# A change to a kernel

A Trainium2 kernel in raw Bass. Each change is traced through the code before it is run; then its result is given, and at the end why.

## The inputs

From the reference program:

~~~python
kernel_name = 'mk_seq_preln_d1_jaxref_r8_1aa4ef'
_drawn_inputs = setup_inputs
def setup_inputs(seed: int=0):
    np.random.seed(seed)
    _w = jnp.asarray
    def _L0_attn_setup():
        import jax, jax.numpy as jnp
        import numpy as np
        B, S, D = (2, 256, 256)
        N_HEADS, N_KV_HEADS = (16, 4)
        HEAD_DIM = D // N_HEADS
        def _apply_rope(xh, positions):
            Dh = xh.shape[-1]
            half = Dh // 2
            freqs = 1.0 / 10000.0 ** (jnp.arange(half, dtype=jnp.float32) / half)
            angles = positions[:, None].astype(jnp.float32) * freqs[None, :]
            cos, sin = (jnp.cos(angles), jnp.sin(angles))
            xp = xh.reshape(*xh.shape[:-1], half, 2)
            x0, x1 = (xp[..., 0], xp[..., 1])
            r0 = x0 * cos - x1 * sin
            r1 = x0 * sin + x1 * cos
            return jnp.stack([r0, r1], axis=-1).reshape(xh.shape)
        key = jax.random.key(seed)
        ks = jax.random.split(key, 5)
        x = jax.random.normal(ks[0], (B, S, D), dtype=jnp.float32)
        W_q = jax.random.normal(ks[1], (D, D), dtype=jnp.float32) * 0.02
        W_k = jax.random.normal(ks[2], (D, N_KV_HEADS * HEAD_DIM), dtype=jnp.float32) * 0.02
        W_v = jax.random.normal(ks[3], (D, N_KV_HEADS * HEAD_DIM), dtype=jnp.float32) * 0.02
        W_o = jax.random.normal(ks[4], (D, D), dtype=jnp.float32) * 0.02
        return {'x': x, 'W_q': W_q, 'W_k': W_k, 'W_v': W_v, 'W_o': W_o}
    _L0_attn_in = _L0_attn_setup()
    def _L0_ffn_setup():
        import jax, jax.numpy as jnp
        import numpy as np
        D_MODEL = 256
        HIDDEN = int(2 * D_MODEL * 4 / 3)
        def ternary_quant(w):
            s = jnp.mean(jnp.abs(w))
            q = jnp.clip(jnp.round(w / s), -1.0, 1.0) * s
            return w + jax.lax.stop_gradient(q - w)
        key = jax.random.key(seed)
        k0, k1, k2, k3 = jax.random.split(key, 4)
        x = jax.random.normal(k0, (4, 512, D_MODEL), dtype=jnp.float32)
        std_in = 1.0 / np.sqrt(D_MODEL)
        std_h = 1.0 / np.sqrt(HIDDEN)
        w1 = jax.random.uniform(k1, (HIDDEN, D_MODEL), jnp.float32, -std_in, std_in)
        w3 = jax.random.uniform(k2, (HIDDEN, D_MODEL), jnp.float32, -std_in, std_in)
        w2 = jax.random.uniform(k3, (D_MODEL, HIDDEN), jnp.float32, -std_h, std_h)
        return {'x': x, 'w1': w1, 'w3': w3, 'w2': w2}
    _L0_ffn_in = _L0_ffn_setup()
    _d = {'L0_attn_x': _L0_attn_in['x'], 'L0_attn_W_q': _L0_attn_in['W_q'], 'L0_attn_W_k': _L0_attn_in['W_k'], 'L0_attn_W_v': _L0_attn_in['W_v'], 'L0_attn_W_o': _L0_attn_in['W_o'], 'L0_ffn_w1': _L0_ffn_in['w1'], 'L0_ffn_w3': _L0_ffn_in['w3'], 'L0_ffn_w2': _L0_ffn_in['w2']}
    _x0 = _d['L0_attn_x']
    _d['L0_attn_x'] = jax.random.normal(jax.random.fold_in(jax.random.key(seed), 1), (4, 256, 256), dtype=_x0.dtype)
    del _x0
    return _d
def setup_inputs(seed=0):
    import zlib
    import numpy as np
    out = dict(_drawn_inputs(seed))
    spreads = {}
    factors = {'L0_attn_W_q': 8.0,
     'L0_attn_W_k': 8.0,
     'L0_attn_W_v': 8.0,
     'L0_attn_W_o': 8.0,
     'L0_ffn_w1': 6.838,
     'L0_ffn_w3': 6.662,
     'L0_ffn_w2': 6.673}
    for name, (base, spread) in spreads.items():
        noise = np.random.default_rng([zlib.crc32(name.encode()), seed]).standard_normal(out[name].shape)
        drawn = base * np.exp(spread * noise) if base else spread * noise
        out[name] = jnp.asarray(drawn.astype(out[name].dtype))
    for name, factor in factors.items():
        out[name] = (out[name] * factor).astype(out[name].dtype)
    return out
~~~

## The kernel

This version passes the check below. Parts that the changes do not touch are left out, as marked.

~~~python
from contextlib import ExitStack
import numpy as np
import concourse.bass as bass
from concourse import mybir
F32 = mybir.dt.float32
BF16 = mybir.dt.bfloat16
F16 = mybir.dt.float16
ALU = mybir.AluOpType
ACT = mybir.ActivationFunctionType
AX = mybir.AxisListType
P = 128
NB, S, D = 4, 256, 256
NT = NB * S // P
HD, NKV, REP = 16, 4, 4
NH = NKV * REP
NQK = NH + NKV
QKV = D + 2 * NKV * HD
KC = D // P
HID = int(2 * D * 4 / 3)
CH = 6
HC = 114
HP = CH * HC
LAST = HID - (CH - 1) * HC
# ... lines 24 to 31 stand in the diff
    ctx = ExitStack()
    with ctx:
        def sb(name, shape, dt=F32):
            return ctx.enter_context(nc.sbuf_tensor(name, shape, dt))
        def sem(name):
            return ctx.enter_context(nc.semaphore(name))
        x_sb = sb("x_sb", [P, NT, D])
        x1 = sb("x1", [P, NT, D])
        wqkv_sb = sb("wqkv_sb", [P, KC, QKV])
        wo_sb = sb("wo_sb", [P, KC, D])
        cst = sb("cst", [P, P + 4 * HD])
        id32 = cst[:, 0:P]
        cos = cst[:, P:P + 2 * HD].rearrange("p (q d) -> p q d", q=2)
        sin = cst[:, P + 2 * HD:P + 4 * HD].rearrange("p (q d) -> p q d", q=2)
        idb = sb("idb", [P, P], BF16)
        idh = sb("idh", [P, P], F16)
        ones = sb("ones", [P, P])
# ... lines 49 to 52 left out
        hn = sb("hn", [P, NT, D])
# ... lines 54 to 70 left out
        oT = sb("oT", [P, 2, KC, P])
        st2 = sb("st2", [P, NT, 6])
        mv2 = sb("mv2", [P, NT, 2])
        rs2 = sb("rs2", [P, NT, 2])
        h2 = sb("h2", [P, 2, D])
        h2T = sb("h2T", [P, 2, KC, NB * S], F16)
        w1n = sb("w1n", [HC, CH, D])
        w3n = sb("w3n", [HC, CH, D])
# ... lines 79 to 84 stand in the diff
        thr = sb("thr", [P, 3])
        nthr = sb("nthr", [P, 3])
        sgate = sb("sgate", [P, 1])
        sout = sb("sout", [P, 2])
# ... lines 89 to 99 stand in the diff
        in_x = [sem(f"in_x{b}") for b in range(NB)]
# ... lines 101 to 107 stand in the diff
        p0k_ready, p1k_ready = sem("p0k_ready"), sem("p1k_ready")
        p0_ready, r1_ready, p1_ready, parts_ready = sem("p0_ready"), sem("r1_ready"), sem("p1_ready"), sem("parts_ready")
        stack_psum, stack_act, stack_dve = sem("stack_psum"), sem("stack_act"), sem("stack_dve")
        max_psum, max_done, nms_ready = sem("max_psum"), sem("max_done"), sem("nms_ready")
        nmT_psum, nmT_ready, mrows = sem("nmT_psum"), sem("nmT_ready"), sem("mrows")
        score_psum, exp_done, pv_done = sem("score_psum"), sem("exp_done"), sem("pv_done")
        ot_ready, o_psum, on_ready = sem("ot_ready"), sem("o_psum"), sem("on_ready")
        oT_psum, oT_ready, wo_psum, x1_ready = sem("oT_psum"), sem("oT_ready"), sem("wo_psum"), sem("x1_ready")
# ... lines 116 to 124 stand in the diff
            def load_x(b):
                sp.dma_start(x_sb[:, 2 * b:2 * b + 2, :],
                             x[b].rearrange("(t p) d -> p t d", p=P)).then_inc(in_x[b], 16)
            load_x(0)
            sp.dma_start(cst[:, :], consts).then_inc(in_cst, 16)
            for i, w in enumerate(wqkv):
                n0 = (0, D, D + NKV * HD)[i]
                sp.dma_start(wqkv_sb[:, :, n0:n0 + w.shape[1]],
# ... lines 133 to 137 left out
            for i, (w, wn) in enumerate(((w1, w1n), (w3, w3n))):
                sp.dma_start(wn[:, 0:CH - 1, :],
                             w[0:(CH - 1) * HC, :].rearrange("(c p) d -> p c d", p=HC)).then_inc(in_w[i], 16)
                sp.dma_start(wn[0:LAST, CH - 1, :], w[(CH - 1) * HC:HID, :]).then_inc(in_w[i], 16)
            sp.dma_start(w2n[:, :, 0:HID], w2.rearrange("(k p) h -> p k h", p=P)).then_inc(in_w[2], 16)
            def max_rows(b):
                sp.wait_ge(nmT_ready, b + 1)
                for m in range(MROW):
                    sp.dma_start(qs[SLOT + m:SLOT + m + 1, b % 2, :, :],
# ... lines 147 to 157 stand in the diff
                                              (vst[:, :, :, HD:HD + 1], 1.0),
                                              (ks[SLOT:SLOT + MROW, :, :, :], 1.0), (ones[:, :], 1.0))):
                nc.gpsimd.memset(dst, value).then_inc(pool_init, 1)
                pool.wait_ge(pool_init, n + 1)
            steps = [0]
            def chain(ins):
                steps[0] += 1
                ins.then_inc(pool_step, 1)
                pool.wait_ge(pool_step, steps[0])
# ... lines 167 to 173 left out
            def rsqrt2(b):
                pool.wait_ge(var2, b + 1)
                rsqrt(rs2, mv2, b).then_inc(rstd2, 1)
            def split(t):
# ... lines 178 to 187 left out
                nc.gpsimd.tensor_tensor(heads(r1), heads(rq), part[:, i, :, 1, :], ALU.subtract).then_inc(r1_ready, 1)
# ... lines 189 to 192 left out
                nc.gpsimd.tensor_tensor(k[:, :, 2, :], heads(r1)[:, NH:NQK], k[:, :, 4, :], ALU.subtract
                                        ).then_inc(parts_ready, 1)
# ... lines 195 to 200 stand in the diff
            split(1)
            rsqrt1(2)
# ... lines 203 to 205 left out
            for b in range(NB):
                if b >= 1:
                    rsqrt2(b - 1)
# ... lines 209 to 215 stand in the diff
            nc.scalar.activation(idb[:, :], id32, ACT.Copy).then_inc(idents, 1)
            nc.scalar.activation(idh[:, :], id32, ACT.Copy).then_inc(idents, 1)
            def evac_hT(t):
                act.wait_ge(hT_psum, t + 1)
                nc.scalar.activation(hT[:, t % 2].rearrange("p k n -> p (k n)"), bank(2 + t % 2, D), ACT.Copy).then_inc(hT_ready, 1)
# ... lines 221 to 233 left out
            def split1(t):
                act.wait_ge(r1_ready, t + 1)
                src = r1[:, t % 4, 0:NH * HD].rearrange("p (h d) -> p h d", d=HD).unsqueeze(2)
                nc.scalar.activation(part[:, t % 4, 0:NH, 3:5, :], src.broadcast_to([P, NH, 2, HD]),
                                     ACT.Copy).then_inc(p1_ready, 1)
            def evac_q(b, i):
                act.wait_ge(stack_psum, 5 * b + i + 1)
                half, qt = i % 2, i // 2
                nc.scalar.activation(qs[0:SLOT, b % 2, 8 * half:8 * half + 8, qt * P:(qt + 1) * P],
                                     ps[0:SLOT, i, :].bitcast(BF16).rearrange("p (h n) -> p h n", n=P),
# ... lines 244 to 250 stand in the diff
                    act.wait_ge(o_psum, 2 * b)
                nc.scalar.activation(ot[:, 2 * half:2 * half + 2, :].rearrange("p k s -> p (k s)"),
                                     bank(6), ACT.Copy).then_inc(ot_ready, 1)
            def exps(b, v):
# ... lines 255 to 258 left out
                src = ps[:, 2 * (n % 2):2 * (n % 2) + 2, :].rearrange("p a s -> p (a s)")
                nc.scalar.activation(pt[:, n % 3].rearrange("p r s -> p (r s)"), src, ACT.Exp,
                                     scale=float(HD) ** -0.5).then_inc(exp_done, 1)
            def split_h2(b, qt):
# ... lines 263 to 283 stand in the diff
                evac_v(t)
                split0(t)
# ... lines 286 to 297 left out
            for b in range(NB):
                t = 2 * b + 4
                if t < NT:
                    evac_hT(t)
                    evac_hT(t + 1)
# ... lines 303 to 310 stand in the diff
                        if v == 1:
                            evac_v(t + 1)
# ... lines 313 to 316 left out
                            split0(t + 1)
                        if v == 5:
# ... lines 319 to 371 stand in the diff
                ins.then_inc(dve_step, 1)
                dve.wait_ge(dve_step, steps[0])
            def stats(src, st, mv, b, signal):
                for qt in range(2):
                    ins = nc.vector.bn_stats(st[:, 2 * b + qt, :], src[:, 2 * b + qt, :])
                    ins.then_inc(dve_step, 1)
                    steps[0] += 1
                dve.wait_ge(dve_step, steps[0])
                for qt in range(2):
                    last = nc.vector.bn_aggr(mv[:, 2 * b + qt, :], st[:, 2 * b + qt, :])
# ... lines 382 to 436 left out
            def normalise(b, qt):
# ... lines 438 to 440 left out
                o = bank(qt).rearrange("p (k r c) -> p k r c", k=NKV, r=REP)
                rd = rden[:, qt].rearrange("p (k r) -> p k r", k=NKV)
                chain(nc.vector.reciprocal(rd, o[:, :, :, HD]))
                nc.vector.tensor_tensor(on[:, qt].rearrange("p r k d -> p k r d"), o[:, :, :, 0:HD],
                                        rd.unsqueeze(3).broadcast_to([P, NKV, REP, HD]),
                                        ALU.mult).then_inc(on_ready, 1)
# ... lines 447 to 453 stand in the diff
                    t = 2 * b + qt
                    if b >= 1:
                        dve.wait_ge(h2T_psum, t - 1)
                    nc.vector.tensor_scalar(h2[:, qt, :], x1[:, t, :], mv2[:, t, 0:1], rs2[:, t, 1:2],
                                            ALU.subtract, ALU.mult).then_inc(h2_ready, 1)
            def split_h2(b, qt):
# ... lines 460 to 470 stand in the diff
                norm1(b)
            rope(0)
            rope(1)
            for b in range(2, NB):
                dve.wait_ge(in_x[b], 16)
                stats(x_sb, st1, mv1, b, var1)
# ... lines 477 to 491 left out
            for b in range(NB):
# ... lines 493 to 495 left out
                    normalise(b - 1, 1)
# ... lines 497 to 502 stand in the diff
                    layer_norm2_stats(b - 1)
                for v in range(8):
                    if b + 1 < NB:
                        row_max(b + 1, 2 * v)
# ... lines 507 to 516 stand in the diff
                    evac_q(b + 2, 1)
                    evac_q(b + 2, 3)
# ... lines 519 to 578 stand in the diff
                pe.wait_ge(normed1, t + 1)
# ... lines 580 to 583 left out
                for k in range(KC):
                    last = nc.tensor.transpose(bank(2 + t % 2)[:, k * P:(k + 1) * P], hn[:, t, k * P:(k + 1) * P], id32)
                last.then_inc(hT_psum, 1)
# ... lines 587 to 609 left out
            def stack_k(b):
# ... lines 611 to 616 left out
                last.then_inc(stack_psum, 1)
            def max_scores(b, w):
                qt, kv, rp = w // 8, (w // 2) % 4, w % 2
                n = 16 * b + w
                if w == 0:
                    pe.wait_ge(stack_act, 2 * b + 2)
                    pe.wait_ge(stack_dve, 3 * b + 3)
                if w == 0 and b >= 1:
# ... lines 625 to 630 stand in the diff
                    last = nc.tensor.matmul(bank(4 + w % 2)[:, r * S:(r + 1) * S],
                                            qs[0:SLOT, b % 2, (2 * rp + r) * NKV + kv, qt * P:(qt + 1) * P],
                                            ks[0:SLOT, b % 2, kv, :], start=True, stop=True)
                last.then_inc(max_psum, 1)
            def scores(b, v):
                n, kv, kt = 8 * b + v, v // 2, v % 2
                if v == 0:
                    pe.wait_ge(mrows, 16 * MROW * (b + 1))
                    pe.wait_ge(pool_init, 4)
                if v == 0:
                    pe.wait_ge(stack_act, 2 * min(b + 2, NB))
                    pe.wait_ge(stack_dve, 3 * min(b + 2, NB) - 1)
# ... lines 643 to 648 stand in the diff
                    last = nc.tensor.matmul(bank(2 * (n % 2) + h), ks[0:SLOT + MROW, b % 2, kv, kt * P:(kt + 1) * P],
                                            qs[0:SLOT + MROW, b % 2, 2 * h * NKV + kv:(2 * h + 1) * NKV + kv + 1:NKV, :],
                                            start=True, stop=True)
                last.then_inc(score_psum, 1)
            def pv(b, v):
                n, kv, kt = 8 * b + v, v // 2, v % 2
                pe.wait_ge(exp_done, n + 1)
                if v == 0:
# ... lines 657 to 662 stand in the diff
                    last = nc.tensor.matmul(ps[VW * r:VW * (r + 1), 6, (kv % 2) * S:(kv % 2 + 1) * S],
                                            vst[:, 2 * b + kt, kv, :], pt[:, n % 3, r, :],
                                            start=(kt == 0), stop=(kt == 1))
                last.then_inc(pv_done, 1)
            def tr_max(b):
                pe.wait_ge(nms_ready, b + 1)
                dst = ps[0:MROW * NH, 5, 0:S // 2].bitcast(BF16)
                for qt in range(2):
                    last = nc.tensor.transpose(dst[:, qt * P:(qt + 1) * P], nms[:, qt].rearrange("p m h -> p (m h)"), idb[:, :])
                last.then_inc(nmT_psum, 1)
            def tr_o(b, qt):
                if qt == 0:
                    pe.wait_ge(ot_ready, 2 * b + 2)
                    pe.wait_ge(stack_act, 2 * min(b + 3, NB))
                    pe.wait_ge(stack_dve, 3 * min(b + 3, NB) - 1)
                for kv in range(NKV):
                    last = nc.tensor.transpose(bank(qt)[:, kv * P:(kv + 1) * P], ot[:, kv, qt * P:(qt + 1) * P], id32)
                last.then_inc(o_psum, 1)
            def tr_on(b, qt):
                pe.wait_ge(on_ready, 2 * b + qt + 1)
                if b + 1 < NB:
                    pe.wait_ge(max_done, 16 * (b + 2))
# ... lines 685 to 705 stand in the diff
            project(1)
# ... lines 707 to 725 left out
            for b in range(NB):
# ... lines 727 to 730 left out
                if t < NT:
                    pe.wait_ge(stack_act, 2 * (b + 2))
                    pe.wait_ge(stack_dve, 3 * (b + 2) - 1)
# ... lines 734 to 738 left out
                if t < NT:
                    if b >= 1:
# ... lines 741 to 746 stand in the diff
                for v in range(8):
                    scores(b, v)
# ... lines 749 to 765 stand in the diff
                    for i in range(4):
                        stack_q(b + 2, i)
                    if b >= 1:
                        pe.wait_ge(h2lo, 2 * b)
                    else:
                        pe.wait_ge(v_ready, 6)
# ... lines 772 to 844 stand in the diff
    freq = (np.float32(1.0) / np.float32(10000.0) ** (np.arange(half, dtype=np.float32) / np.float32(half))).astype(np.float32)
    ang = np.arange(S, dtype=np.float32)[:, None] * freq[None, :]
    c, s = np.cos(ang).astype(np.float32), np.sin(ang).astype(np.float32)
    cos = np.repeat(c, 2, axis=1)
    sin = np.stack([-s, s], axis=-1).reshape(S, HD)
# ... lines 850 to 864 left out
~~~

## The check

Each version is built for the chip and then run in the instruction-level simulator with its race detector on. The run must end, and the outputs must be finite and agree with the reference within bounds. A version can fail by a data race, a semaphore race, a deadlock, NaN or inf, wrong values, a read of memory that it has not written, or a refusal by the build. The simulator fills memory that was never written with NaN and refuses most reads of bytes that still belong to an earlier tile.

## Change 1, to the kernel above

~~~diff
--- before.py
+++ after.py
@@ -24,8 +24,8 @@
 SLOT = 6 * HD
 MROW = 3
 EPS = 1e-5
-GT = 512
-NG = NB * S // GT
+UPS = (1, 2, 1, 2, 1, 2, 1, 2)
+NU = NB * CH
 W3SHIFT = 2.0 ** -6
 VW = 32
 def build(nc, x, wqkv, wo, w1, w3, w2, consts, out):
@@ -79,6 +79,7 @@
         w2n = sb("w2n", [P, KC, HP])
         tern = sb("tern", [P, 3, CH * D], F16)
         tpos = sb("tpos", [P, CH * D], F16)
+        tneg = sb("tneg", [P, CH * D], F16)
         wabs = sb("wabs", [P, CH * D], BF16)
         wsum = sb("wsum", [P, 3])
         scl = sb("scl", [P, 3])
@@ -89,11 +90,11 @@
         w1T = sb("w1T", [P, KC, HP], F16)
         w3T = sb("w3T", [P, KC, HP], F16)
         w2T = sb("w2T", [HC, CH, D], F16)
-        u = sb("u", [HC, 2, GT])
-        uv = sb("uv", [HC, 2, GT])
-        g = sb("g", [HC, 2, GT])
-        gT = sb("gT", [HC, 2, CH, GT], F16)
-        y = sb("y", [P, 2, D])
+        u = sb("u", [HC, 3, S])
+        uv = sb("uv", [HC, 3, S])
+        g = sb("g", [HC, 3, S])
+        gT = sb("gT", [HC, 2, NU, S], F16)
+        y = hn
         ps = ctx.enter_context(nc.psum_tensor("ps", [P, 8, 512], F32))
         def bank(i, n=512):
             return ps[:, i, 0:n]
@@ -101,7 +102,7 @@
         in_cst, in_wqkv, in_wo = sem("in_cst"), sem("in_wqkv"), sem("in_wo")
         in_w = [sem(f"in_w{i}") for i in range(3)]
         pool_init, dve_pad, idents = sem("pool_init"), sem("dve_pad"), sem("idents")
-        dve_step, pool_step, act_step = sem("dve_step"), sem("pool_step"), sem("act_step")
+        dve_step, pool_step = sem("dve_step"), sem("pool_step")
         var1, rstd1, normed1 = sem("var1"), sem("rstd1"), sem("normed1")
         hT_psum, hT_ready, qkv_psum = sem("hT_psum"), sem("hT_ready"), sem("qkv_psum")
         rope_prod, v_ready, roped = sem("rope_prod"), sem("v_ready"), sem("roped")
@@ -116,9 +117,19 @@
         var2, rstd2, h2_ready, h2T_psum = sem("var2"), sem("rstd2"), sem("h2_ready"), sem("h2T_psum")
         h2hi, h2lo = sem("h2hi"), sem("h2lo")
         wsum_ready, wtot_psum, scale_ready, tern_ready = sem("wsum_ready"), sem("wtot_psum"), sem("scale_ready"), sem("tern_ready")
-        wT_psum, wT_ready = sem("wT_psum"), sem("wT_ready")
+        wT_psum, wT_act, wT_dve = sem("wT_psum"), sem("wT_act"), sem("wT_dve")
         up_psum, tanh_done, g_ready, ghi, glo = sem("up_psum"), sem("tanh_done"), sem("g_ready"), sem("ghi"), sem("glo")
-        down_psum, y_ready, stored = sem("down_psum"), sem("y_ready"), [sem(f"stored{i}") for i in range(2)]
+        down_psum, y_ready, stored = sem("down_psum"), sem("y_ready"), sem("stored")
+        def proj_bank(b, qt):
+            return bank((6, 3)[qt] if b == NB - 1 else 4 + qt, D)
+        def up_bank(n):
+            return 4 + n % 2 if n < NU - CH else (4, 5, 1)[n % 3]
+        def down_bank(t):
+            return bank((7, 2, 7)[t // 2])[:, (t % 2) * D:(t % 2 + 1) * D] if t < NT - 2 else bank((2, 3)[t % 2], D)
+        def h2_bank(b, qt):
+            return bank(qt if b == NB - 1 else 7, D).rearrange("p (k n) -> p k n", k=KC)
+        def first_unit(v):
+            return sum(UPS[:v])
         block = ctx.enter_context(nc.Block())
         @block.sync
         def _(sp):
@@ -147,11 +158,13 @@
                                  nmT[m * NH:(m + 1) * NH, b % 2, :]).then_inc(mrows, 16)
             for b in range(NB):
                 max_rows(b)
-            for t in range(NT):
-                sp.wait_ge(y_ready, t + 1)
-                sp.dma_start(out[t // 2, (t % 2) * P:(t % 2 + 1) * P, :], y[:, t % 2, :]).then_inc(stored[t % 2], 16)
-            for i in range(2):
-                sp.wait_ge(stored[i], 16 * (NT // 2))
+            for b in range(NB - 1):
+                sp.wait_ge(y_ready, b + 1)
+                sp.dma_start(out[b].rearrange("(t p) d -> p t d", p=P), y[:, 2 * b:2 * b + 2, :]).then_inc(stored, 16)
+            for qt in range(2):
+                sp.wait_ge(y_ready, NB + qt)
+                sp.dma_start(out[NB - 1, qt * P:(qt + 1) * P, :], y[:, NT - 2 + qt, :]).then_inc(stored, 16)
+            sp.wait_ge(stored, 16 * (NB + 1))
         @block.gpsimd
         def _(pool):
             for n, (dst, value) in enumerate(((mhalf[:, :], -0.5), (vst[:, :, :, :], 0.0),
@@ -195,6 +208,20 @@
                 pool.wait_ge(p1_ready, t + 1)
                 nc.gpsimd.tensor_tensor(q[:, :, 5, :], heads(r1)[:, 0:NH], q[:, :, 4, :], ALU.subtract
                                         ).then_inc(parts_ready, 1)
+            def ternary(i):
+                if i == 0:
+                    pool.wait_ge(scale_ready, 3)
+                n, m = (HC, CH * D) if i < 2 else (P, KC * HP)
+                src = (w1n, w3n, w2n)[i][:, :, :].rearrange("p c d -> p (c d)")
+                chain(nc.gpsimd.tensor_scalar(tpos[0:n, 0:m], src, thr[0:n, i:i + 1], None, ALU.is_gt))
+                chain(nc.gpsimd.tensor_scalar(tneg[0:n, 0:m], src, nthr[0:n, i:i + 1], None, ALU.is_lt))
+                nc.gpsimd.tensor_tensor(tern[0:n, i, 0:m], tneg[0:n, 0:m], tpos[0:n, 0:m],
+                                        ALU.subtract).then_inc(tern_ready, 1)
+                pool.wait_ge(tern_ready, i + 1)
+            def gate_lo(n):
+                pool.wait_ge(ghi, n + 1)
+                nc.gpsimd.tensor_tensor(gT[:, 1, n, :], g[:, n % 3, :], gT[:, 0, n, :],
+                                        ALU.subtract).then_inc(glo, 1)
             rsqrt1(0)
             rsqrt1(1)
             split(0)
@@ -209,7 +236,12 @@
                 if b + 2 < NB:
                     split(2 * b + 4)
                     split(2 * b + 5)
-            rsqrt2(NB - 1)
+                if b < 3:
+                    ternary(b)
+            for n in range(NU):
+                if n == 2 * CH + 3:
+                    rsqrt2(NB - 1)
+                gate_lo(n)
         @block.scalar
         def _(act):
             act.wait_ge(in_cst, 16)
@@ -244,7 +276,7 @@
                                      ACT.Copy).then_inc(stack_act, 1)
             def evac_oT(b, qt):
                 act.wait_ge(oT_psum, 2 * b + qt + 1)
-                nc.scalar.activation(oT[:, qt].rearrange("p k n -> p (k n)"), bank(4 + qt, D), ACT.Copy).then_inc(oT_ready, 1)
+                nc.scalar.activation(oT[:, qt].rearrange("p k n -> p (k n)"), proj_bank(b, qt), ACT.Copy).then_inc(oT_ready, 1)
             def evac_ot(b, half):
                 act.wait_ge(pv_done, 8 * b + 4 * half + 4)
                 if b >= 1 and half == 0:
@@ -263,21 +295,35 @@
                 t = 2 * b + qt
                 act.wait_ge(h2T_psum, t + 1)
                 nc.scalar.activation(h2T[:, 0, :, t * P:(t + 1) * P],
-                                     bank(7, D).rearrange("p (k n) -> p k n", k=KC), ACT.Copy).then_inc(h2hi, 1)
+                                     h2_bank(b, qt), ACT.Copy).then_inc(h2hi, 1)
             def weight_sums():
                 for i, wn in enumerate((w1n, w3n, w2n)):
                     n = HC if i < 2 else P
                     act.wait_ge(in_w[i], 32 if i < 2 else 16)
                     if i == 0:
-                        act.wait_ge(dve_pad, 5)
+                        act.wait_ge(dve_pad, 4)
                     else:
-                        act.wait_ge(act_step, i)
+                        act.wait_ge(wsum_ready, i)
                     src = wn[:, :, :].rearrange("p c d -> p (c d)")
                     m = src.shape[1]
                     nc.scalar.activation(wabs[0:n, 0:m], src, ACT.Abs,
-                                         accum_out=wsum[0:n, i:i + 1]).then_inc(act_step, 1)
-                act.wait_ge(act_step, 3)
-                nc.scalar.activation(idh[:, :], idb[:, :], ACT.Copy).then_inc(wsum_ready, 1)
+                                         accum_out=wsum[0:n, i:i + 1]).then_inc(wsum_ready, 1)
+            def evac_wT(w):
+                for k in range(KC):
+                    act.wait_ge(wT_psum, 2 * w + k + 1)
+                    nc.scalar.activation((w1T, w3T)[w][:, k, :], bank(6 + k).bitcast(F16)[:, 0:HP], ACT.Copy,
+                                         scale=1.0 if w == 0 else W3SHIFT).then_inc(wT_act, 1)
+            def tanh(n):
+                act.wait_ge(up_psum, n + 1)
+                if n == 0:
+                    act.wait_ge(scale_ready, 4)
+                if n >= 3:
+                    act.wait_ge(g_ready, n - 2)
+                nc.scalar.activation(u[:, n % 3, :], ps[0:HC, up_bank(n), 0:S], ACT.Tanh,
+                                     scale=sgate[0:HC, :]).then_inc(tanh_done, 1)
+            def gate_hi(n):
+                act.wait_ge(g_ready, n + 1)
+                nc.scalar.activation(gT[:, 0, n, :], g[:, n % 3, :], ACT.Copy).then_inc(ghi, 1)
             evac_hT(0)
             evac_hT(1)
             for t in range(2):
@@ -303,8 +349,15 @@
                 if b >= 1:
                     evac_oT(b - 1, 0)
                     evac_oT(b - 1, 1)
+                if b >= 2:
+                    evac_wT(b - 2)
                 for v in range(8):
                     exps(b, v)
+                    if b == NB - 1:
+                        for n in range(first_unit(v), first_unit(v + 1)):
+                            if n >= 1:
+                                gate_hi(n - 1)
+                            tanh(n)
                     if t < NT:
                         if v == 0:
                             evac_v(t)
@@ -319,53 +372,36 @@
                             split1(t + 1)
                     if v == 4:
                         evac_ot(b, 0)
-                    if b >= 1 and v == 5:
+                    if b >= 1 and v == (3 if b == NB - 1 else 5):
                         split_h2(b - 1, 0)
-                    if b >= 1 and v == 7:
+                    if b >= 1 and v == (5 if b == NB - 1 else 7):
                         split_h2(b - 1, 1)
                 evac_ot(b, 1)
                 if b + 2 < NB:
                     evac_q(b + 2, 0)
                     evac_q(b + 2, 2)
-            evac_oT(NB - 1, 0)
-            evac_oT(NB - 1, 1)
-            for i in range(6):
-                act.wait_ge(wT_psum, i + 1)
-                k = i % 2
-                if i < 4:
-                    dst = (w1T, w3T)[i // 2][:, k, :]
-                    src = bank(4 + k).bitcast(F16)[:, 0:HP]
-                    nc.scalar.activation(dst, src, ACT.Copy, scale=1.0 if i < 2 else W3SHIFT).then_inc(wT_ready, 1)
-                else:
-                    dst = w2T[:, :, k * P:(k + 1) * P]
-                    src = ps[0:HC, 4 + k, :].bitcast(F16)[:, 0:CH * P].rearrange("p (c n) -> p c n", c=CH)
-                    nc.scalar.activation(dst, src, ACT.Copy).then_inc(wT_ready, 1)
-            split_h2(NB - 1, 0)
-            split_h2(NB - 1, 1)
-            for gi in range(NG):
-                for c in range(CH + 1):
-                    n = gi * CH + c
-                    if c < CH:
-                        act.wait_ge(up_psum, n + 1)
-                        if n == 0:
-                            act.wait_ge(scale_ready, 2)
-                        if n >= 2:
-                            act.wait_ge(g_ready, n - 1)
-                        nc.scalar.activation(u[:, n % 2, :], ps[0:HC, 2 * (n % 2), :], ACT.Tanh,
-                                             scale=sgate[0:HC, :]).then_inc(tanh_done, 1)
-                    if c >= 1:
-                        m = n - 1
-                        act.wait_ge(g_ready, m + 1)
-                        if gi >= 1:
-                            act.wait_ge(down_psum, 4 * gi)
-                        nc.scalar.activation(gT[:, 0, c - 1, :], g[:, m % 2, :], ACT.Copy).then_inc(ghi, 1)
+            b, n = NB - 1, 2 * CH
+            gate_hi(n - 1)
+            tanh(n)
+            evac_oT(b, 0)
+            evac_oT(b, 1)
+            gate_hi(n)
+            for i in range(1, 4):
+                tanh(n + i)
+                gate_hi(n + i)
+            split_h2(b, 0)
+            split_h2(b, 1)
+            tanh(n + 4)
+            for n in range(2 * CH + 5, NU):
+                tanh(n)
+                gate_hi(n - 1)
+            gate_hi(NU - 1)
         @block.vector
         def _(dve):
             nc.vector.memset(w1n[96:HC, CH - 1, :], 0.0).then_inc(dve_pad, 1)
             nc.vector.memset(w3n[96:HC, CH - 1, :], 0.0).then_inc(dve_pad, 1)
             nc.vector.memset(w2n[:, :, HID:HP], 0.0).then_inc(dve_pad, 1)
             nc.vector.memset(wsum[:, :], 0.0).then_inc(dve_pad, 1)
-            nc.vector.memset(scl[:, :], 0.0).then_inc(dve_pad, 1)
             steps = [0]
             def chain(ins):
                 steps[0] += 1
@@ -447,7 +483,7 @@
             def residual(b, qt):
                 t = 2 * b + qt
                 dve.wait_ge(wo_psum, t + 1)
-                nc.vector.tensor_tensor(x1[:, t, :], x_sb[:, t, :], bank(4 + qt, D), ALU.add).then_inc(x1_ready, 1)
+                nc.vector.tensor_tensor(x1[:, t, :], x_sb[:, t, :], proj_bank(b, qt), ALU.add).then_inc(x1_ready, 1)
             def norm2(b):
                 dve.wait_ge(rstd2, b + 1)
                 for qt in range(2):
@@ -460,11 +496,42 @@
                 t = 2 * b + qt
                 dve.wait_ge(h2hi, t + 1)
                 sl = slice(t * P, (t + 1) * P)
-                nc.vector.tensor_tensor(h2T[:, 1, :, sl], bank(7, D).rearrange("p (k n) -> p k n", k=KC),
+                nc.vector.tensor_tensor(h2T[:, 1, :, sl], h2_bank(b, qt),
                                         h2T[:, 0, :, sl], ALU.subtract).then_inc(h2lo, 1)
             def layer_norm2_stats(b):
                 dve.wait_ge(x1_ready, 2 * b + 2)
                 stats(x1, st2, mv2, b, var2)
+            def scales():
+                dve.wait_ge(wtot_psum, 1)
+                nc.vector.tensor_scalar(scl[:, :], bank(4, 3), 1.0 / (HID * D), None, ALU.mult).then_inc(scale_ready, 1)
+                dve.wait_ge(scale_ready, 1)
+                nc.vector.tensor_scalar(thr[:, :], scl[:, :], 0.5, None, ALU.mult).then_inc(scale_ready, 1)
+                nc.vector.tensor_scalar(nthr[:, :], scl[:, :], -0.5, None, ALU.mult).then_inc(scale_ready, 1)
+                nc.vector.tensor_scalar(sgate[:, :], scl[:, 0:1], -0.5, None, ALU.mult).then_inc(scale_ready, 1)
+                chain(nc.vector.tensor_tensor(sout[:, 0:1], scl[:, 0:1], scl[:, 1:2], ALU.mult))
+                chain(nc.vector.scalar_tensor_tensor(sout[:, 1:2], sout[:, 0:1], -0.5 / W3SHIFT, scl[:, 2:3],
+                                                     ALU.mult, ALU.mult))
+            def evac_w2T():
+                for k in range(KC):
+                    dve.wait_ge(wT_psum, 4 + k + 1)
+                    nc.vector.tensor_copy(w2T[:, :, k * P:(k + 1) * P],
+                                          ps[0:HC, 2 + k, :].bitcast(F16)[:, 0:CH * P].rearrange("p (c n) -> p c n", c=CH)
+                                          ).then_inc(wT_dve, 1)
+            def gate(n):
+                yb = ps[0:HC, up_bank(n), :]
+                dve.wait_ge(tanh_done, n + 1)
+                if n >= 3:
+                    dve.wait_ge(glo, n - 2)
+                chain(nc.vector.scalar_tensor_tensor(uv[:, n % 3, :], u[:, n % 3, :], 1.0, yb[:, 0:S],
+                                                     ALU.add, ALU.mult))
+                nc.vector.tensor_tensor(g[:, n % 3, :], uv[:, n % 3, :], yb[:, S:2 * S], ALU.mult).then_inc(g_ready, 1)
+            def output(n):
+                dve.wait_ge(down_psum, n + 1)
+                t = 2 * n if n < NB - 1 else NB - 1 + n
+                e = t + 2 if n < NB - 1 else t + 1
+                src = ps[:, (7, 2, 7, 2, 3)[n], 0:(e - t) * D].rearrange("p (t d) -> p t d", d=D)
+                nc.vector.scalar_tensor_tensor(y[:, t:e, :], src, sout[:, 1:2], x1[:, t:e, :],
+                                               ALU.mult, ALU.add).then_inc(y_ready, 1)
             for b in range(2):
                 dve.wait_ge(in_x[b], 16)
                 stats(x_sb, st1, mv1, b, var1)
@@ -497,6 +564,10 @@
                 if t < NT:
                     rope(t)
                     rope(t + 1)
+                if b == 0:
+                    scales()
+                if b == NB - 1:
+                    evac_w2T()
                 if b >= 1:
                     residual(b - 1, 0)
                     residual(b - 1, 1)
@@ -507,10 +578,13 @@
                         row_max(b + 1, 2 * v + 1)
                     if b >= 1 and v == 0:
                         norm2(b - 1)
-                    if b >= 1 and v == 6:
+                    if b >= 1 and v == (3 if b == NB - 1 else 6):
                         split_h2(b - 1, 0)
-                    if b >= 1 and v == 7:
+                    if b >= 1 and v == (5 if b == NB - 1 else 7):
                         split_h2(b - 1, 1)
+                    if b == NB - 1:
+                        for n in range(first_unit(v), first_unit(v + 1)):
+                            gate(n)
                 if b + 1 < NB:
                     split_max(b + 1)
                 if b + 2 < NB:
@@ -519,60 +593,27 @@
                     evac_k(b + 2)
                 if b + 1 < NB:
                     evac_max(b + 1)
-                if b == NB - 1:
-                    dve.wait_ge(wtot_psum, 1)
-                    chain(nc.vector.tensor_scalar(scl[:, :], bank(4, 3), 1.0 / (HID * D), None, ALU.mult))
-                    nc.vector.tensor_scalar(thr[:, :], scl[:, :], 0.5, None, ALU.mult)
-                    nc.vector.tensor_scalar(nthr[:, :], scl[:, :], -0.5, None, ALU.mult)
-                    nc.vector.tensor_scalar(sgate[:, :], scl[:, 0:1], -0.5, None, ALU.mult).then_inc(scale_ready, 1)
-                    chain(nc.vector.tensor_tensor(sout[:, 0:1], scl[:, 0:1], scl[:, 1:2], ALU.mult))
-                    nc.vector.scalar_tensor_tensor(sout[:, 1:2], sout[:, 0:1], -0.5 / W3SHIFT, scl[:, 2:3],
-                                                   ALU.mult, ALU.mult).then_inc(scale_ready, 1)
-                    for i, wn in enumerate((w1n, w3n, w2n)):
-                        n = HC if i < 2 else P
-                        src = wn[:, :, :].rearrange("p c d -> p (c d)")
-                        m = src.shape[1]
-                        chain(nc.vector.tensor_scalar(tpos[0:n, 0:m], src, thr[0:n, i:i + 1], None, ALU.is_gt))
-                        nc.vector.scalar_tensor_tensor(tern[0:n, i, 0:m], src, nthr[0:n, i:i + 1], tpos[0:n, 0:m],
-                                                       ALU.is_lt, ALU.subtract).then_inc(tern_ready, 1)
-                        dve.wait_ge(tern_ready, i + 1)
-            b = NB - 1
+            b, n = NB - 1, 2 * CH
             normalise(b, 0)
             normalise(b, 1)
+            output(0)
+            gate(n)
+            gate(n + 1)
             residual(b, 0)
             residual(b, 1)
             layer_norm2_stats(b)
+            gate(n + 2)
             norm2(b)
+            gate(n + 3)
+            output(1)
             split_h2(b, 0)
             split_h2(b, 1)
-            def gate(n):
-                yb = 2 * (n % 2)
-                dve.wait_ge(tanh_done, n + 1)
-                if n >= 2:
-                    dve.wait_ge(glo, n - 1)
-                chain(nc.vector.scalar_tensor_tensor(uv[:, n % 2, :], u[:, n % 2, :], 1.0, ps[0:HC, yb, :],
-                                                     ALU.add, ALU.mult))
-                nc.vector.tensor_tensor(g[:, n % 2, :], uv[:, n % 2, :], ps[0:HC, yb + 1, :],
-                                        ALU.mult).then_inc(g_ready, 1)
-            def gate_lo(n):
-                gi, c = n // CH, n % CH
-                dve.wait_ge(ghi, n + 1)
-                nc.vector.tensor_tensor(gT[:, 1, c, :], g[:, n % 2, :], gT[:, 0, c, :],
-                                        ALU.subtract).then_inc(glo, 1)
-            for gi in range(NG):
-                for c in range(CH + 1):
-                    n = gi * CH + c
-                    if c < CH:
-                        gate(n)
-                    if c >= 1:
-                        gate_lo(n - 1)
-                for j in range(GT // P):
-                    t = gi * (GT // P) + j
-                    dve.wait_ge(down_psum, t + 1)
-                    if t >= 2:
-                        dve.wait_ge(stored[t % 2], 16 * (t // 2))
-                    nc.vector.scalar_tensor_tensor(y[:, t % 2, :], bank(6 + t % 2, D), sout[:, 1:2], x1[:, t, :],
-                                                   ALU.mult, ALU.add).then_inc(y_ready, 1)
+            for n in range(2 * CH + 4, NU):
+                gate(n)
+                if n == NU - 3:
+                    output(2)
+            output(3)
+            output(4)
         @block.tensor
         def _(pe):
             def tr_h(t):
@@ -625,6 +666,8 @@
                     pe.wait_ge(nmT_ready, b)
                 if w == 0 and b >= 2:
                     pe.wait_ge(x1_ready, 2 * (b - 1))
+                if n == 16:
+                    pe.wait_ge(scale_ready, 1)
                 if n >= 2:
                     pe.wait_ge(max_done, n - 1)
                 for r in range(2):
@@ -643,6 +686,8 @@
                     pe.wait_ge(hT_ready, min(2 * b + 6, NT))
                     if b >= 1:
                         pe.wait_ge(on_ready, 2 * b)
+                if b == NB - 1 and v == 1:
+                    pe.wait_ge(wT_dve, 2)
                 if n >= 2:
                     pe.wait_ge(exp_done, n - 1)
                 for h in range(2):
@@ -657,6 +702,8 @@
                     pe.wait_ge(v_ready, min(2 * b + 5, NT))
                     if b >= 1:
                         pe.wait_ge(ot_ready, 2 * b)
+                    if b >= 2:
+                        pe.wait_ge(wT_act, 2 * (b - 1))
                 if v == 4:
                     pe.wait_ge(ot_ready, 2 * b + 1)
                 for r in range(REP):
@@ -685,21 +732,68 @@
                     pe.wait_ge(nmT_ready, b + 2)
                 o = on[:, qt].rearrange("p r k d -> p (r k d)")
                 for k in range(KC):
-                    last = nc.tensor.transpose(bank(4 + qt)[:, k * P:(k + 1) * P], o[:, k * P:(k + 1) * P], id32)
+                    last = nc.tensor.transpose(proj_bank(b, qt)[:, k * P:(k + 1) * P], o[:, k * P:(k + 1) * P], id32)
                 last.then_inc(oT_psum, 1)
             def out_proj(b, qt):
                 pe.wait_ge(oT_ready, 2 * b + qt + 1)
                 if b == 0 and qt == 0:
                     pe.wait_ge(in_wo, 16)
                 for k in range(KC):
-                    last = nc.tensor.matmul(bank(4 + qt, D), oT[:, qt, k, :], wo_sb[:, k, :],
+                    last = nc.tensor.matmul(proj_bank(b, qt), oT[:, qt, k, :], wo_sb[:, k, :],
                                             start=(k == 0), stop=(k == KC - 1))
                 last.then_inc(wo_psum, 1)
             def tr_h2(b, qt):
                 pe.wait_ge(h2_ready, 2 * b + qt + 1)
                 for k in range(KC):
-                    last = nc.tensor.transpose(bank(7)[:, k * P:(k + 1) * P], h2[:, qt, k * P:(k + 1) * P], id32)
+                    last = nc.tensor.transpose(h2_bank(b, qt)[:, k, :], h2[:, qt, k * P:(k + 1) * P], id32)
                 last.then_inc(h2T_psum, 1)
+            def tr_w(w, k, bk):
+                pe.wait_ge(tern_ready, w + 1)
+                for c in range(CH):
+                    if w < 2:
+                        last = nc.tensor.transpose(bank(bk).bitcast(F16)[:, c * HC:(c + 1) * HC],
+                                                   tern[0:HC, w, c * D + k * P:c * D + (k + 1) * P], idh[0:HC, 0:HC])
+                    else:
+                        last = nc.tensor.transpose(ps[0:HC, bk, :].bitcast(F16)[:, c * P:(c + 1) * P],
+                                                   tern[:, 2, k * HP + c * HC:k * HP + (c + 1) * HC], idh[:, :])
+                last.then_inc(wT_psum, 1)
+            def up(n):
+                f, c = n // CH, n % CH
+                if c == 0:
+                    pe.wait_ge(h2lo, 2 * f + 2)
+                if n == 0:
+                    pe.wait_ge(wT_act, 4)
+                    pe.wait_ge(x1_ready, 2 * NB - 2)
+                if 2 <= n < NU - CH + 2:
+                    pe.wait_ge(g_ready, n - 1)
+                if n == NU - CH + 2:
+                    pe.wait_ge(h2lo, 2 * NB)
+                if n >= NU - CH + 3:
+                    pe.wait_ge(g_ready, n - 2)
+                for m, wT in enumerate((w1T, w3T)):
+                    for i in range(2 * KC):
+                        k, part_ = i // 2, i % 2
+                        last = nc.tensor.matmul(ps[0:HC, up_bank(n), m * S:(m + 1) * S], wT[:, k, c * HC:(c + 1) * HC],
+                                                h2T[:, part_, k, f * S:(f + 1) * S],
+                                                start=(i == 0), stop=(i == 2 * KC - 1))
+                last.then_inc(up_psum, 1)
+            def down_chunk(t, c):
+                f, j = t // 2, t % 2
+                for h in range(2):
+                    last = nc.tensor.matmul(down_bank(t), gT[:, h, f * CH + c, j * P:(j + 1) * P], w2T[:, c, :],
+                                            start=(c == 0 and h == 0), stop=(c == CH - 1 and h == 1))
+                return last
+            def down(t):
+                pe.wait_ge(glo, CH * (t // 2 + 1))
+                if t == 0:
+                    pe.wait_ge(wT_dve, 2)
+                    pe.wait_ge(h2lo, 2 * NB - 2)
+                if t == 4:
+                    pe.wait_ge(y_ready, 1)
+                for c in range(CH):
+                    last = down_chunk(t, c)
+                if t % 2:
+                    last.then_inc(down_psum, 1)
             tr_h(0)
             tr_h(1)
             project(0)
@@ -741,6 +835,22 @@
                         pe.wait_ge(ot_ready, 2 * b)
                     project(t)
                     project(t + 1)
+                if b == 0:
+                    pe.wait_ge(wsum_ready, 3)
+                    pe.wait_ge(pool_init, 5)
+                    pe.wait_ge(max_done, 16)
+                    nc.tensor.matmul(bank(4, 3), ones[:, :], wsum[:, :], start=True, stop=True).then_inc(wtot_psum, 1)
+                if b == 2:
+                    pe.wait_ge(idents, 2)
+                if b >= 2:
+                    pe.wait_ge(ot_ready, 2 * b)
+                    tr_w(b - 2, 0, 6)
+                    pe.wait_ge(stack_dve, 3 * NB)
+                    pe.wait_ge(h2lo, 2 * b - 2)
+                    tr_w(b - 2, 1, 7)
+                if b == NB - 1:
+                    tr_w(2, 0, 2)
+                    tr_w(2, 1, 3)
                 if b >= 1:
                     out_proj(b - 1, 0)
                     out_proj(b - 1, 1)
@@ -749,17 +859,23 @@
                     if b + 1 < NB:
                         max_scores(b + 1, 2 * v)
                         max_scores(b + 1, 2 * v + 1)
+                    if b == NB - 1:
+                        for n in range(first_unit(v), first_unit(v + 1)):
+                            up(n)
                     if v >= 1:
                         pv(b, v - 1)
-                    if b >= 1 and v == 3:
+                    if b >= 1 and v == (2 if b == NB - 1 else 3):
                         pe.wait_ge(v_ready, min(2 * b + 6, NT))
                         pe.wait_ge(stack_dve, 3 * min(b + 2, NB))
                         if b >= 2:
                             pe.wait_ge(h2lo, 2 * b - 2)
+                            pe.wait_ge(wT_act, 2 * (b - 1))
                         tr_h2(b - 1, 0)
-                    if b >= 1 and v == 6:
+                    if b >= 1 and v == (4 if b == NB - 1 else 6):
                         pe.wait_ge(h2lo, 2 * b - 1)
                         tr_h2(b - 1, 1)
+                    if b == NB - 1 and v >= 6:
+                        down(v - 6)
                 pv(b, 7)
                 if b + 2 < NB:
                     pe.wait_ge(exp_done, 8 * b + 8)
@@ -772,73 +888,38 @@
                     stack_k(b + 2)
                 if b + 1 < NB:
                     tr_max(b + 1)
-                if b == NB - 1:
-                    pe.wait_ge(wsum_ready, 1)
-                    pe.wait_ge(pool_init, 5)
-                    pe.wait_ge(x1_ready, 2 * b)
-                    nc.tensor.matmul(bank(4, 3), ones[:, :], wsum[:, :], start=True, stop=True).then_inc(wtot_psum, 1)
-            b = NB - 1
+            b, n = NB - 1, 2 * CH
             tr_o(b, 0)
             tr_o(b, 1)
+            up(n)
             tr_on(b, 0)
             tr_on(b, 1)
+            up(n + 1)
             out_proj(b, 0)
             out_proj(b, 1)
+            up(n + 2)
+            down(2)
+            up(n + 3)
+            down(3)
+            tr_h2(b, 0)
+            tr_h2(b, 1)
+            up(n + 4)
+            up(n + 5)
+            up(n + 6)
+            up(n + 7)
+            down(4)
+            up(n + 8)
+            down(5)
+            pe.wait_ge(y_ready, 2)
             pe.wait_ge(x1_ready, 2 * NB)
-            pe.wait_ge(idents, 2)
-            for i in range(6):
-                k, w = i % 2, i // 2
-                pe.wait_ge(tern_ready, w + 1)
-                if i >= 2:
-                    pe.wait_ge(wT_ready, i - 1)
-                for c in range(CH):
-                    if w < 2:
-                        src = tern[0:HC, w, c * D + k * P:c * D + (k + 1) * P]
-                        last = nc.tensor.transpose(bank(4 + k).bitcast(F16)[:, c * HC:(c + 1) * HC], src, idh[0:HC, 0:HC])
-                    else:
-                        src = tern[:, 2, k * HP + c * HC:k * HP + (c + 1) * HC]
-                        last = nc.tensor.transpose(ps[0:HC, 4 + k, :].bitcast(F16)[:, c * P:(c + 1) * P], src, idh[:, :])
-                last.then_inc(wT_psum, 1)
-            pe.wait_ge(h2lo, 2 * NB - 2)
-            tr_h2(b, 0)
-            pe.wait_ge(h2lo, 2 * NB - 1)
-            tr_h2(b, 1)
-            def up(n):
-                gi, c = n // CH, n % CH
-                yb = 2 * (n % 2)
-                if c == 0:
-                    pe.wait_ge(h2lo, (gi + 1) * (GT // P))
-                if n == 0:
-                    pe.wait_ge(wT_ready, 4)
-                    pe.wait_ge(on_ready, 2 * NB)
-                if n >= 2:
-                    pe.wait_ge(g_ready, n - 1)
-                for m, wT in enumerate((w1T, w3T)):
-                    for i in range(2 * KC):
-                        k, part_ = i // 2, i % 2
-                        last = nc.tensor.matmul(ps[0:HC, yb + m, :], wT[:, k, c * HC:(c + 1) * HC],
-                                                h2T[:, part_, k, gi * GT:(gi + 1) * GT],
-                                                start=(i == 0), stop=(i == 2 * KC - 1))
-                last.then_inc(up_psum, 1)
-            def down(gi, j):
-                t = gi * (GT // P) + j
-                if j == 0:
-                    pe.wait_ge(glo, CH * (gi + 1))
-                if t == 0:
-                    pe.wait_ge(wT_ready, 6)
-                    pe.wait_ge(h2lo, 2 * NB)
-                if t >= 2:
-                    pe.wait_ge(y_ready, t - 1)
-                for c in range(CH):
-                    for h in range(2):
-                        last = nc.tensor.matmul(bank(6 + t % 2, D), gT[:, h, c, j * P:(j + 1) * P], w2T[:, c, :],
-                                                start=(c == 0 and h == 0), stop=(c == CH - 1 and h == 1))
-                last.then_inc(down_psum, 1)
-            for gi in range(NG):
-                for c in range(CH):
-                    up(gi * CH + c)
-                for j in range(GT // P):
-                    down(gi, j)
+            for c in range(CH):
+                if c < 3:
+                    up(n + 9 + c)
+                pe.wait_ge(glo, 3 * CH + c + 1)
+                for t in (6, 7):
+                    last = down_chunk(t, c)
+                    if c == CH - 1:
+                        last.then_inc(down_psum, 1)
 _W = ("L0_attn_W_q", "L0_attn_W_k", "L0_attn_W_v", "L0_attn_W_o", "L0_ffn_w1", "L0_ffn_w3", "L0_ffn_w2")
 def _constants():
     half = HD // 2
~~~

### Trace

1. The hunks in order.
- Constants: GT/NG go; `UPS`, `NU = 24` arrive.
- Buffers: `tneg` added; `u`, `uv`, `g` become 3 slots of 256; `gT` gets 24 unit slots; `y = hn`.
- Semaphores: `act_step` goes; `wT_act`, `wT_dve` and a single `stored` arrive. Bank helpers are new.
- Sync: stores per batch, the last batch in two halves.
- Pool: `ternary`, `gate_lo`, and a later `rsqrt2(NB - 1)`.
- Scalar: `weight_sums` signals differently; `evac_wT`, `tanh`, `gate_hi`; `split_h2` of batch 2 moves to v = 3 and 5; new tail.
- Vector: `scl` memset dropped; `scales`, `evac_w2T`, `gate`, `output`; gates inside the v loop; new tail.
- Tensor: `tr_w`, `up`, `down_chunk`, `down`; weight sum matmul at b = 0; units inside batch 3; new tail.

2. Are the weight scales complete before use? `scales` waits `wtot_psum` 1, writes all three columns of `scl`, and waits `scale_ready` 1. `thr`, `nthr` and `sgate` then raise it to 2, 3 and 4. Pool waits 3 and Scalar's first tanh waits 4. The `wsum` memset remains under `dve_pad` 4, so dropping the `scl` memset leaves nothing unwritten. Bank 4 is protected on both sides by `max_done` 16 and by `if n == 16: pe.wait_ge(scale_ready, 1)`. The call site of `weight_sums()` is in left-out lines, so its position is not judged.

3. Who writes `tneg` and `tpos` first? Pool does, each under `chain`, over `[0:n, 0:m]`; the subtract reads the same range. (w<-h) minus (w>h) is the sign convention of the old code. Both operands are in SBUF, which GpSimd may access. `pool.wait_ge(tern_ready, i + 1)` holds back the reuse. Closed.

4. Weight transposes. At b = 2, bank 6 waits `ot_ready` 4; bank 7 waits `stack_dve` 12 and `h2lo` 2. Scalar's `evac_wT(0)` raises `wT_act` to 2, which `pv(2, 0)` awaits. At b = 3, `tr_w(2, ...)` uses banks 2 and 3; `ot_ready` 6 follows the final exps of batch 2 on Scalar, and `scores(3, 1)` waits `wT_dve` 2. Those bank lifetimes are separated.

5. Three-slot rotation. `tanh(n)` waits `g_ready` n-2, meaning gate(n-3) has read u. `gate(n)` waits `glo` n-2, meaning the low split of n-3 has read g. For n = 3 both waits are 1, for n = 23 both are 21. Slots are safe. In banks, up(2) waits `g_ready` 1 for bank 4; up(20) takes bank 1 after `h2lo` 8; up(21) waits `g_ready` 19 for bank 4 from unit 18.

6. Unit schedule for batch 3. `first_unit` gives 0, 1, 3, 4, 6, 7, 9, 10, 12. So v = 0 holds unit 0, v = 1 holds 1 and 2, v = 2 holds 3, v = 3 holds 4 and 5, v = 5 holds 7 and 8.
- Scalar in each v runs exps, then for each unit `gate_hi(n - 1)` and `tanh(n)`, then the attention work, and last `split_h2`.
- Vector in each v runs `norm2` at v = 0, then `split_h2` at 3 and 5, and only then `gate(n)`.

7. First trips. v = 0: Scalar tanh(0), Vector norm2(2), gate(0). v = 1: Scalar gate_hi(0) waits `g_ready` 1, met; tanh(1); gate_hi(1) waits `g_ready` 2. Vector's gate(1) needs only `tanh_done` 2, met; then tanh(2), gate(2). v = 2: gate_hi(2), tanh(3), gate(3). Tensor issues `tr_h2(2, 0)` here, so `h2T_psum` can reach 5. No block so far.

8. v = 3. Does the two-unit group work around the split?
- Scalar: exps(3, 3), gate_hi(3) waits `g_ready` 4, met by gate(3); tanh(4); then n = 5 brings gate_hi(4), with `act.wait_ge(g_ready, n + 1)`, so `g_ready` 5. Only gate(4) gives the fifth increment.
- Vector: before gate(4) stands `if b >= 1 and v == (3 if b == NB - 1 else 6): split_h2(b - 1, 0)`. With t = 4 it executes `dve.wait_ge(h2hi, t + 1)`, `h2hi` 5.
- `h2hi` is raised only by Scalar's `split_h2`. Batches 0 and 1 have given 4. The fifth is Scalar's `split_h2(2, 0)`, placed at the end of its v = 3 body, after the whole unit loop, hence after gate_hi(4).

9. Can this cycle be escaped? Scalar waits for gate(4), Vector's gate(4) is behind the wait for `h2hi` 5, and `h2hi` 5 is behind Scalar's wait. Each wait stands in its own engine's program order, and the Trainium skill's PSUM page calls the ScalarE and VectorE queues strict FIFO. No other engine increments `g_ready` or `h2hi`: Pool raises `glo`, Tensor raises `up_psum` and `h2T_psum`. The cycle does not depend on timing. The same shape recurs at v = 5: gate_hi(7) before `split_h2(2, 1)` on Scalar, the reverse on Vector.

10. Tail, briefly. The proj banks 6 and 3 are read by `residual` before down(6) and down(7), guarded by `x1_ready` 8 and `y_ready` 2. down(4) reuses bank 7 after `y_ready` 1. `rsqrt2(3)` follows gate_lo(14), and Vector's norm2(3) comes after gate(14), so that link does not close a cycle. `output(0)` writes `hn` long after `tr_h` has read it, through `down_psum`. Accumulation groups interleaved in the last loop lie in separate banks 2 and 3.

11. Space: `gT` adds 12288 bytes, `tneg` 3072; the three gate buffers save 3072 and `y` 2048, a growth of 10240 bytes per partition. The prior total cannot be formed from printed lines.

12. Weighing: the bank and slot handovers traced close by named waits. The Scalar and Vector orders at batch 3, v = 3 form a cycle through `g_ready` 5 and `h2hi` 5, certain on every schedule and met before any output is stored. The forecast is a hang.

Verdict before the run: it deadlocks (chance of passing: 3 in 100).

### Result

The version deadlocked.

~~~text
DeadlockException: Deadlock detected!
simulate(): machine quiescent with 51 timeline(s) still parked — deadlock:
  core 0 I-1060: parked on SemWait { wait: SyncWait { sync_type: semaphore, id: 153, ant_name: Some("h2hi"), wait_mode: sem_ge_imm, wait_value: Some(5), wait_reg: None }, receive_overhead_ns: 7 }
  core 0 I-2150: parked on SemWait { wait: SyncWait { sync_type: semaphore, id: 164, ant_name: Some("g_ready"), wait_mode: sem_ge_imm, wait_value: Some(5), wait_reg: None }, receive_overhead_ns: 29 }
  core 0 I-266: parked on SemWait { wait: SyncWait { sync_type: semaphore, id: 165, ant_name: Some("ghi"), wait_mode: sem_ge_imm, wait_value: Some(5), wait_reg: None }, receive_overhead_ns: 35 }
~~~

## Trying a fix

Steps 8 and 9 found this: `I-1060` is Vector's `h2hi` 5 wait, `I-2150` Scalar's `g_ready` 5 wait; Pool's `ghi` 5 wait follows. Issuing the group's gates before Vector's `split_h2` matches Scalar's order and cures `v == 5` with the same move.

~~~diff
--- before.py
+++ after.py
@@ -579,11 +579,11 @@
                     if b >= 1 and v == 0:
                         norm2(b - 1)
+                    if b == NB - 1:
+                        for n in range(first_unit(v), first_unit(v + 1)):
+                            gate(n)
                     if b >= 1 and v == (3 if b == NB - 1 else 6):
                         split_h2(b - 1, 0)
                     if b >= 1 and v == (5 if b == NB - 1 else 7):
                         split_h2(b - 1, 1)
-                    if b == NB - 1:
-                        for n in range(first_unit(v), first_unit(v + 1)):
-                            gate(n)
                 if b + 1 < NB:
                     split_max(b + 1)
~~~

Gates 4 and 5 now need no fifth `h2hi`, so Scalar reaches its split. Tensor's `h2lo` 5 wait stands after `up(6)`, which needs only `g_ready` 5; `down(0)` gets `h2lo` 6 after gates 7 and 8. The printed tail traces without another cycle. Later batches of waits never ran, so a hidden race or a wrong value in the new tail remains the main risk. No space is added. Chance of passing: 86 in 100.

The patched version passed the check.

The pass confirms that the new order ends the cycle at v = 3 and lets the tail run correctly in the simulator; no chip ran it. The patch cures the fault. No run tested v = 5 alone. It gives up issuing Vector's splits ahead of the gates; moving Scalar's `split_h2` before its unit loop is another place (not run). The forecast says `up(6)` "needs only `g_ready` 5", but with `c == 0` it also waits `h2lo` 4. The forecast also gives `I-2150` to Scalar, but the message names no engine, and by the code both Scalar's `gate_hi(4)` and Tensor's `up(6)` stop at `g_ready` 5. If the numbers follow the printed order of the engine blocks, `I-2150`, above Vector's `I-1060`, is Tensor's wait. Scalar's own wait is then among the parked timelines that are not printed, and the cycle stays the same.

## Why change 1 failed

Two in-order engines deadlock when each waits for an increment that the other issues only behind its own wait. The rule comes from the code's program order plus the Trainium skill's PSUM page, which calls the ScalarE and VectorE queues strict FIFO. In the earlier passing kernel all gates stood after the attention loop and after the last splits. A chip would hang too (not run).

The trace in hindsight. The decisive work is in steps 8 and 9, which hold: they set the two engines' orders side by side, and the message gives the values they found.

Step 2 left the place of `weight_sums()` open because its lines are left out, and step 11 could not form the space total. The simulated run settles that the build accepted the kernel, space included.

The deadlock stopped the first run before v = 5 and before the tail of step 10. The patched version ran through both and passed. That agrees with the handovers of step 10; that the old order would also have blocked at v = 5 still rests on the code.

To carry over. When per-unit work is interleaved into an existing loop on two engines that signal each other, write both engines' orders for each kind of trip, including one that holds more than one unit, and check that no wait precedes the increment that the other engine needs to supply it.
